# Reordering of the Vector work around products 7, 5, 3 and 4 in the six-schedule batches, with new SBUF tags for two sets of left sums

A Trainium2 kernel in Tile, reviewed for correctness before it was run.

## The reference

~~~python
import numpy as np
import jax
import jax.numpy as jnp
def _softmax(x, axis=-1):
    return jax.nn.softmax(x, axis=axis)
def _gelu(x):
    return jax.nn.gelu(x, approximate=True)
def _silu(x):
    return jax.nn.silu(x)
def _sigmoid(x):
    return jax.nn.sigmoid(x)
def _layernorm(x, axis=-1, eps=1e-05):
    m = jnp.mean(x, axis=axis, keepdims=True)
    v = jnp.var(x, axis=axis, keepdims=True)
    return (x - m) / jnp.sqrt(v + eps)
def _scatter_add(tgt, idx, src, axis=0):
    return tgt.at[idx].add(src)
def _segment_sum(src, seg, n):
    return jax.ops.segment_sum(src, seg, n)
kernel_name = 'mk_xattn_seq_d1_seqx_r2_d3dc25'
def setup_inputs(seed: int=0):
    np.random.seed(seed)
    _w = jnp.asarray
    def _rec_inputs():
        import jax
        import jax.numpy as jnp
        _rk = jax.random.key(seed)
        x = -0.0003929 + 0.9999 * jax.random.normal(jax.random.fold_in(_rk, 1), (8, 512, 1024), jnp.float32)
        _lenS = 512 - jax.random.randint(jax.random.fold_in(_rk, 7), (8,), 0, max(1, 512 // 4) + 1, jnp.int32)
        _lenS2 = 512 - jax.random.randint(jax.random.fold_in(_rk, 8), (8,), 0, max(1, 512 // 4) + 1, jnp.int32)
        _ctx_2048P = jax.random.normal(jax.random.fold_in(_rk, 11), (8, 16, 1024), jnp.float32)
        _ctx_2048c = jax.random.dirichlet(jax.random.fold_in(_rk, 511), 0.3 * jnp.ones((16,), jnp.float32), (8, 512))
        _ctx_2048t = jnp.einsum('bsk,bkd->bsd', _ctx_2048c, _ctx_2048P)
        _ctx_2048t = _ctx_2048t * jax.lax.rsqrt(jnp.mean(jnp.square(_ctx_2048t)) + 1e-12) * 0.953939
        ctx_2048 = 2.81802e-05 + 1.00001 * (_ctx_2048t + 0.3 * jax.random.normal(jax.random.fold_in(_rk, 611), (8, 512, 1024), jnp.float32))
        return (x, ctx_2048)
    x, ctx_2048 = _rec_inputs()
    def _L0_xattn_setup():
        import jax, jax.numpy as jnp
        import numpy as np
        B, C1, C2, N = (8, 512, 512, 1024)
        D = C2 // 8
        key = jax.random.key(seed)
        ks = jax.random.split(key, 8)
        s1 = 1.0 / np.sqrt(C1)
        s2 = 1.0 / np.sqrt(C2)
        return {'x1': jax.random.normal(ks[0], (B, C1, N), jnp.float32), 'x2': jax.random.normal(ks[1], (B, C2, N), jnp.float32), 'Wq': jax.random.uniform(ks[2], (D, C1), jnp.float32, -s1, s1), 'bq': jax.random.uniform(ks[3], (D,), jnp.float32, -s1, s1), 'Wk': jax.random.uniform(ks[4], (D, C2), jnp.float32, -s2, s2), 'bk': jax.random.uniform(ks[5], (D,), jnp.float32, -s2, s2), 'Wv': jax.random.uniform(ks[6], (C1, C2), jnp.float32, -s2, s2), 'bv': jax.random.uniform(ks[7], (C1,), jnp.float32, -s2, s2)}
    _L0_xattn_all = _L0_xattn_setup()
    _L0_xattn_in = {k: v for k, v in _L0_xattn_all.items() if k in ('Wq', 'bq', 'Wk', 'bk', 'Wv', 'bv')}
    del _L0_xattn_all
    return {'x': x, 'ctx_2048': ctx_2048, 'L0_xattn_Wq': _L0_xattn_in['Wq'], 'L0_xattn_bq': _L0_xattn_in['bq'], 'L0_xattn_Wk': _L0_xattn_in['Wk'], 'L0_xattn_bk': _L0_xattn_in['bk'], 'L0_xattn_Wv': _L0_xattn_in['Wv'], 'L0_xattn_bv': _L0_xattn_in['bv']}
def reference(x, ctx_2048, L0_xattn_Wq, L0_xattn_bq, L0_xattn_Wk, L0_xattn_bk, L0_xattn_Wv, L0_xattn_bv):
    import jax
    import jax.numpy as jnp
    def _L0_xattn_ref(x1, x2, Wq, bq, Wk, bk, Wv, bv):
        import jax, jax.numpy as jnp
        import numpy as np
        B, C1, C2, N = (8, 512, 512, 1024)
        D = C2 // 8
        q = jnp.einsum('bcn,dc->bnd', x1, Wq) + bq
        k = jnp.einsum('bcn,dc->bdn', x2, Wk) + bk[:, None]
        v = jnp.einsum('bcn,dc->bdn', x2, Wv) + bv[:, None]
        attn = jax.nn.softmax(jnp.einsum('bnd,bdm->bnm', q, k), axis=2)
        attn_out = jnp.einsum('bcm,bnm->bcn', v, attn)
        return attn_out + x1
    x = _L0_xattn_ref(x, ctx_2048, L0_xattn_Wq, L0_xattn_bq, L0_xattn_Wk, L0_xattn_bk, L0_xattn_Wv, L0_xattn_bv)
    return x
_drawn_inputs = setup_inputs
def setup_inputs(seed=0):
    import zlib
    import numpy as np
    out = dict(_drawn_inputs(seed))
    spreads = {}
    factors = {'L0_xattn_bq': 2.746, 'L0_xattn_bk': 8.0}
    for name, (base, spread) in spreads.items():
        noise = np.random.default_rng([zlib.crc32(name.encode()), seed]).standard_normal(out[name].shape)
        drawn = base * np.exp(spread * noise) if base else spread * noise
        out[name] = jnp.asarray(drawn.astype(out[name].dtype))
    for name, factor in factors.items():
        out[name] = (out[name] * factor).astype(out[name].dtype)
    return out
~~~

## The kernel before

This version passed the check below.

Parts that the change does not touch are left out, as marked.

~~~python
from contextlib import ExitStack
import concourse.bass as bass
import concourse.tile as tile
from concourse import mybir
from concourse.bass import ts
from concourse.bass_isa import ReduceOp
from concourse._compat import with_exitstack
F32 = mybir.dt.float32
AF = mybir.ActivationFunctionType
ALU = mybir.AluOpType
@with_exitstack
def kernel_body(
    ctx: ExitStack,
    tc: tile.TileContext,
    x1: bass.AP,
    x2: bass.AP,
    x2T: bass.AP,
    x1h: bass.AP,
    x2h: bass.AP,
    wqk: bass.AP,
    wvT: bass.AP,
    out: bass.AP,
):
    nc = tc.nc
    P = 128
    B, C, N = x1.shape
    D = 64
    CT = C // P
    H = 512
    MH = N // P // 2
    WARM = 7
    lo, hi = slice(0, D), slice(D, 2 * D)
    const = ctx.enter_context(tc.tile_pool(name="const", bufs=1))
    sb = ctx.enter_context(tc.tile_pool(name="sb", bufs=1))
    dram = ctx.enter_context(
        tc.tile_pool(name="dram", bufs=2, space=bass.MemoryType.DRAM)
    )
    ps_s = ctx.enter_context(
        tc.tile_pool(name="ps_s", bufs=4, space=bass.MemoryType.PSUM)
    )
    ps_a = ctx.enter_context(
        tc.tile_pool(name="ps_a", bufs=1, space=bass.MemoryType.PSUM)
    )
    wqk_sb = const.tile([P, 2, wqk.shape[2]], F32, name="wqk_sb")
# ... lines 45 to 47 left out
    w = {
        k: const.tile([P, 2, C // 2], F32, name=f"w_{k}")
        for k in ("11", "12", "21", "22", "S1", "S2", "S4")
    }
    def load_values():
# ... lines 53 to 55 left out
    def left_sums(a, *ks):
        for k in ks:
            if k == "S3":
                nc.vector.tensor_tensor(a["21"], a["11"], a["21"], ALU.subtract)
                a["S3"] = a["21"]
            elif k == "S4":
                nc.vector.tensor_tensor(a[k], a["12"], a["S2"], ALU.subtract)
            else:
                x, y = {"S1": ("21", "22"), "S2": ("11", "S1")}[k]
                nc.vector.tensor_tensor(a[k], a[x], a[y], ALU.subtract)
    def value_sums(*ks):
        for k in ks:
            out, x, y, op = {
                "S1": ("S1", "21", "22", ALU.add),
                "S2": ("S2", "S1", "11", ALU.subtract),
                "S3": ("21", "11", "21", ALU.subtract),
                "S4": ("S4", "12", "S2", ALU.subtract),
            }[k]
            nc.vector.tensor_tensor(w[out], w[x], w[y], op)
# ... lines 75 to 84 left out
    def load_x(s, x):
        s.x = sb.tile([P, CT, N], F32, tag="x", name=f"x_{s.b}_{x.tensor.name}")
        for c in range(CT):
            nc.sync.dma_start(s.x[:, c, :], x[s.b, ts(c, P), :])
    def load_a(s, *ks):
        for k in ks:
            s.a[k] = sb.tile(
# ... lines 92 to 94 left out
    def sum_a(s, *ks):
        for k in ks:
            if k != "S3":
                s.a[k] = sb.tile([P, MH, C // 2], F32, tag=f"a{k}", name=f"a{k}_{s.b}")
        left_sums(s.a, *ks)
    def copied_s4(s):
        s.a["S4"] = sb.tile([P, MH, C // 2], F32, tag="aS4", name=f"aS4_{s.b}")
        nc.scalar.mul(s.a["S4"], s.a["S2"], -1.0)
    def add_s4(s):
        nc.gpsimd.dma_start(s.a["S4"], x2T[s.b, 0, 1], accum_op=ALU.add)
    def begin_s1(s):
        s.a["S1"] = sb.tile([P, MH, C // 2], F32, tag="aS1", name=f"aS1_{s.b}")
# ... lines 107 to 109 left out
    def negate(s, k):
        if k == "S2":
            s.a[k] = sb.tile([P, MH, C // 2], F32, tag="aS2", name=f"aS2_{s.b}")
# ... lines 113 to 117 left out
    def project(s, nm, w_sb, bank=None):
        if bank:
            ps = ps_a.tile([P, H], F32, tag=bank, name=f"ps_{nm}_{s.b}")
        else:
            ps = ps_s.tile([P, H], F32, tag="s", name=f"ps_{nm}_{s.b}")
# ... lines 123 to 132 left out
    def queries(s, bank=None):
        ps = project(s, "q", wq_sb, bank)
        s.q = sb.tile([P, N], F32, tag="q", name=f"q_{s.b}", bufs=2)
# ... lines 136 to 144 left out
    def keys(s, bank=None):
        ps = project(s, "k", wk_sb, bank)
        s.k = sb.tile([P, H], F32, tag="k", name=f"k_{s.b}")
        nc.scalar.activation(s.k, ps, AF.Identity, bias=bk_sb)
    def scores(s, h, i, bank=None, parts=(slice(0, 512),)):
        if i == 0:
            s.e[h] = sb.tile([P, 2, MH, H], F32, tag=f"e{h}", name=f"e_{s.b}_{h}")
        e = s.e[h]
        name = f"{s.b}_{h}_{i}"
        ps = [
            ps_a.tile([P, H], F32, tag=f"{bank}{g}", name=f"ps_s{bank}{g}_{name}")
            if bank else ps_s.tile([P, H], F32, tag="s", name=f"ps_s{g}_{name}")
# ... lines 157 to 170 left out
    def fold(s, h, i, kind, op):
        e = s.e[h]
        if i == 1:
            s.mx[h] = sb.tile([P, 2, H], F32, tag="fold", name=f"{kind}_{s.b}_{h}", bufs=2)
# ... lines 175 to 183 left out
    def highest(s, h, halves=True):
        if halves:
            fold_halves(s, h, ALU.max)
        s.top[h] = sb.tile([P, H], F32, tag="top", name=f"top_{s.b}_{h}", bufs=2)
# ... lines 188 to 191 left out
    def total_0(s):
        s.mx[0] = f = sb.tile([P, 2, H], F32, tag="fold", name=f"sum_{s.b}_0", bufs=2)
# ... lines 194 to 196 left out
        s.den[0] = sb.tile([P, H], F32, tag="den", name=f"den_{s.b}_0", bufs=2)
        nc.gpsimd.partition_all_reduce(s.den[0], f[:, 0, :], P, ReduceOp.add)
        s.few[0] = sb.tile([D, 2, H // P], F32, tag="fews", name=f"fews_{s.b}", bufs=2)
# ... lines 200 to 202 left out
    def sum_1(s):
        t = s.t["T3"]
        s.mx[1] = sb.tile([P, 2, H], F32, tag="fold", name=f"sum_{s.b}_1", bufs=2)
# ... lines 206 to 210 left out
    def reduce_total(s, h):
        s.den[h] = sb.tile([P, H], F32, tag="den", name=f"den_{s.b}_{h}", bufs=2)
        nc.gpsimd.partition_all_reduce(s.den[h], s.mx[h][:, 0, :], P, ReduceOp.add)
        s.few[h] = sb.tile([P, H // P], F32, tag="few", name=f"few_{s.b}_{h}", bufs=2)
# ... lines 215 to 217 left out
    def invert(s, h):
        few = s.few[h]
        s.row[h] = row = dram.tile([1, H], F32, tag="row", name=f"row_{s.b}_{h}")
# ... lines 221 to 226 left out
    def spread(s, h):
        s.rden[h] = s.den[h]
        queue = nc.sync if s.b >= B - 2 else nc.gpsimd
        queue.dma_start(s.rden[h], s.row[h].broadcast_to([P, H]))
    def shares(s, h):
        invert(s, h)
        spread(s, h)
    def first_exponentials(s, g, i):
        e = s.e[0][:, g, i, :]
        nc.vector.tensor_tensor(e, e, s.top[0], ALU.subtract)
        nc.scalar.activation(e, e, AF.Exp)
    def lower(s, h, i):
        e = s.e[h][:, :, i, :]
        top = s.top[h].unsqueeze(1).to_broadcast([P, 2, H])
        nc.vector.tensor_tensor(e, e, top, ALU.subtract)
    def lowers(s, h, of, to):
        for i in range(of, to):
            lower(s, h, i)
            yield
    def exponential(s, h, i):
        e = s.e[h][:, :, i, :]
        nc.scalar.activation(e, e, AF.Exp)
    def exponentials(s, h, i):
        lower(s, h, i)
        exponential(s, h, i)
    def right_sums(t, k):
# ... lines 253 to 259 left out
    def open_t(s):
        for n in ("T1", "T2"):
            s.t[n] = sb.tile([P, MH, H], F32, tag=f"e{n}", name=f"e{n}_{s.b}")
# ... lines 263 to 265 left out
    def copy_t4(s, parts=(0, 2)):
        if parts[0] == 0:
            s.t["T4"] = sb.tile([P, MH, H], F32, tag="eT4", name=f"eT4_{s.b}")
        t4 = s.t["T4"]
        for i in parts:
            nc.scalar.mul(t4[:, i : i + 2, :], s.t["21"][:, i : i + 2, :], -1.0)
    def add_t4(s):
        t4 = s.t["T4"]
        for i in (0, 2):
            nc.gpsimd.dma_start(t4[:, i : i + 2, :], s.t["T2"][:, i : i + 2, :], accum_op=ALU.add)
# ... lines 276 to 286 left out
    def copy_u6(s, j):
        if j == 0:
            s.tmp[6] = sb.tile([P, 2, H], F32, tag="u6", name=f"uy6_{s.b}")
        nc.scalar.copy(s.tmp[6][:, j, :], s.bank["a", j])
    def copy_u1(s, j):
        if j == 0:
            s.tmp[1] = sb.tile([P, 2, H], F32, tag="y22" if s.six else "yT1", name=f"uy1_{s.b}")
# ... lines 294 to 301 left out
    def parts_6(s, k0):
# ... lines 303 to 311 left out
        s.tmp[6] = sb.tile([P, 2, H], F32, tag="u6", name=f"uy6_{s.b}")
# ... lines 313 to 316 left out
    def keys_parts(s):
        ps = ps_s.tile([P, H], F32, tag="s", name=f"ps_k_{s.b}")
        s.k = sb.tile([P, H], F32, tag="k", name=f"k_{s.b}")
# ... lines 320 to 328 left out
    def sum_y(s, k):
        y = s.y
        if k == "T2":
            for n in ("T1", "T2", "T4"):
                y[n] = sb.tile([P, 2, H], F32, tag=f"y{n}", name=f"y{n}_{s.b}")
# ... lines 334 to 336 left out
    def copy_yt4(s):
        nc.scalar.mul(s.y["T4"], s.y["T2"], -1.0)
    HALVES = left, right = slice(0, H // 2), slice(H // 2, H)
    MULT = {
# ... lines 341 to 344 left out
        5: ("S1", "T1", "a", False),
        3: ("S4", "22", "a", False),
        4: ("22", "T4", "c", False),
    }
    def o_bank(s, bank):
        return {"a": "c", "c": "a"}[bank] if s.b == B - 1 else bank
    def multiply(s, stage, i, left, right, n_k, hook=None, rows=range(2)):
# ... lines 352 to 357 left out
        for j in rows:
            if opens:
                s.bank[bank, j] = ps_a.tile(
# ... lines 361 to 372 left out
            if i in (1, 6, 5):
                if j == 0:
                    s.tmp[i] = sb.tile([P, 2, H], F32, tag=f"u{i}", name=f"u{stage}{i}_{s.b}")
# ... lines 376 to 378 left out
    def multiply_o1(s):
        for j in range(2):
            s.bank["p", j] = ps = ps_s.tile([P, H], F32, tag="s", name=f"ps_o1{j}_{s.b}")
# ... lines 382 to 385 left out
            s.bank["a", j] = a = ps_a.tile([P, H], F32, tag=f"a{j}", name=f"ps_oa{j}_{s.b}_1")
            nc.scalar.copy(a, ps)
    LEFT = (
        ("S3", "11", "21", ALU.subtract),
        ("S2", "S3", "22", ALU.subtract),
        ("S1", "21", "22", ALU.add),
        ("S4", "12", "S2", ALU.add),
    )
    def weave(*streams):
        streams = list(streams)
        while streams:
# ... lines 397 to 406 left out
    LEFT_SUM = (
        ("S3", "21", "11", ALU.subtract),
        ("S2", "22", "S3", ALU.subtract),
        ("S1", "21", "22", ALU.subtract),
        ("S4", "12", "S2", ALU.subtract),
    )
    def left_stream(s, i, x, tag):
        v = {f"{p + 1}{q + 1}": x[:, ts(q, MH // 2), ts(p, P)] for p in range(2) for q in range(2)}
        sums = sb.tile([P, 4, MH // 2, P], F32, tag=tag, name=f"aI{i}_{s.b}")
        s.inner[i] = v
        for z, (k, x, y, op) in enumerate(LEFT_SUM if i in (1, 2) else LEFT):
            v[k] = sums[:, z]
            nc.vector.tensor_tensor(v[k], v[x], v[y], op)
            yield
    def inner_left(s, i, x, tag):
        weave(left_stream(s, i, x, tag))
    def right_stream(s, i, x, *tags):
        half = x.shape[1] // 2
# ... lines 425 to 427 left out
        sums = [sb.tile(shape, F32, tag=t, name=f"eI{i}{t}_{s.b}") for t in tags]
        if i in (1, 2):
            for z, k in enumerate(("T1", "T2", "T4", "T3")):
                v[k] = sums[z // last][:, z % last]
            s.inner[i, "t"], s.inner[i, "m"] = v, sums[-1][:, last - 2 : last]
            for k, x, y, op in (
                ("T3", "22", "12", ALU.add),
                ("T2", "T3", "11", ALU.subtract),
                ("T1", "12", "11", ALU.subtract),
                ("T4", "21", "T2", ALU.subtract),
            ):
                nc.vector.tensor_tensor(v[k], v[x], v[y], op)
# ... lines 440 to 445 left out
        )
        s.inner[i, "t"] = v | {"T1": both[:, 0], "T3": both[:, 1], "T2": t2, "T4": t4}
        yield
        nc.vector.tensor_tensor(t2, both[:, 0], v["22"], ALU.subtract)
# ... lines 450 to 452 left out
    def inner_right(s, i, x, *tags):
        weave(right_stream(s, i, x, *tags))
    def inner_product(s, i, z, ps, opens, *copies):
        ka, kb, _, _ = MULT[z]
# ... lines 457 to 468 left out
    def inner_parts(s, i):
        ks = ("third", "chain") if i in ((1, 6, 7) if s.six else (2, 7)) else ("chain", "third")
        of = {k: ps_s.tile([P, H], F32, tag="s", name=f"ps_i{i}{k}_{s.b}")[:, left] for k in ks}
        return of["chain"], of["third"]
    def left_values(i, k):
        x = w[k]
        inner_w[i] = v = {f"{p + 1}{q + 1}": x[:, q : q + 1, ts(p, P)] for p in range(2) for q in range(2)}
        if i == "o3":
            sums = sb.tile([P, 4, 1, P], F32, tag="aS1", name=f"w_I{k}")
        else:
            sums = const.tile([P, 4, 1, P], F32, name=f"w_I{k}")
# ... lines 480 to 487 left out
    def multiply_573(s):
        s.inner["o7"], s.inner["o3"] = inner_w["o7"], inner_w["o3"]
        a = [ps_a.tile([P, H], F32, tag=f"a{j}", name=f"ps_oa{j}_{s.b}_7") for j in range(2)]
        chain, third = inner_parts(s, "o7")
        d = [ps_s.tile([P, H], F32, tag="s", name=f"ps_od{j}_{s.b}_3") for j in range(2)]
        for j in range(2):
            s.bank["a", j], s.bank["d", j] = a[j], d[j]
        v = sb.tile([P, H], F32, tag="top", name=f"vo73_{s.b}", bufs=2)
        v7, v3, copy = v[:, left], v[:, right], nc.scalar.copy
        u5 = s.tmp[5] = sb.tile([P, 2, H], F32, tag="u5", name=f"uo5_{s.b}")
# ... lines 498 to 518 left out
        for x in ORDER573:
# ... lines 520 to 534 left out
            elif x[0] == 4:
                part, k = divmod(x[1], 2)
                if x[1] == 2:
                    s.bank["last"] = last = ps_a.tile([P, H], F32, tag="c0", name="ps_last")
# ... lines 539 to 542 left out
                nc.tensor.matmul(
                    ps[:, n],
                    w["22"][:, k, ts(j, P)],
                    s.y["T4"][:, k, n],
                    start=part == 1 and k == 0,
                    stop=k == 1,
# ... lines 549 to 566 left out
    def multiply_57(s, hook):
        s.inner["o7"] = inner_w["o7"]
        on, fresh = o_bank(s, "a"), o_bank(s, "c")
        bank = [ps_a.tile([P, H], F32, tag=f"{fresh}{j}", name=f"ps_o{fresh}{j}_{s.b}_7") for j in range(2)]
        s.bank[fresh, 0], s.bank[fresh, 1] = b0, b1 = bank
        chain, third = inner_parts(s, "o7")
        if s.one:
            v = sb.tile([P, H], F32, tag="top", name=f"vo7_{s.b}", bufs=2)[:, left]
        else:
            v = sb.tile([P, 2, H], F32, tag="aI3", name=f"vo7_{s.b}")[:, 0, left]
        s.tmp[5] = sb.tile([P, 2, H], F32, tag="u5", name=f"uo5_{s.b}")
        def plain(i, j, *ks):
            ps, (ka, kb) = s.bank[on, j], (("S1", "T1"), ("S4", "22"))[i == 3]
            for k in ks:
                nc.tensor.matmul(
# ... lines 582 to 610 left out
    def multiply_seeded(s, i, v_tag, hooks={}, bank=None):
        bank = bank or MULT[i][2]
        def fresh(j):
            s.bank[bank, j] = ps = ps_a.tile(
# ... lines 615 to 619 left out
        if v_tag == "top" or s.b == B - 1 and v_tag == "r":
            v = sb.tile([P, H], F32, tag="top", name=f"v{i}_{s.b}", bufs=2)[:, left]
        else:
            v = sb.tile([P, 2, H], F32, tag=v_tag, name=f"v{i}_{s.b}")[:, 0, left]
# ... lines 624 to 626 left out
        def step(z, ps, opens, out=None, of=None):
            inner_product(s, i, z, ps, opens)
            if out is not None:
                nc.scalar.copy(out, of)
            if z in hooks:
                hooks[z]()
        step(1, chain, True, b0[:, left], chain)
        step(7, third, not seeded, v, third)
        if s.six and i == 6:
            s.v6 = v
# ... lines 637 to 658 left out
    def multiply_41(s):
        s.inner["o1"] = inner_w["o1"]
        last = s.b == B - 1
        *inner, four0, four1 = (
            ps_s.tile([P, H], F32, tag="s", name=f"ps_i4{k}_{s.b}")
# ... lines 664 to 666 left out
        c, a = (
            [ps_a.tile([P, H], F32, tag=f"{k}{j}", name=f"ps_o{k}{j}_{s.b}_1") for j in range(2)] for k in (to, grow)
# ... lines 669 to 671 left out
        if last:
            v = sb.tile([P, H], F32, tag="top", name=f"v41_{s.b}", bufs=2)
        else:
            v = sb.tile([P, 2, H], F32, tag="r", name=f"v41_{s.b}")[:, 0]
# ... lines 676 to 685 left out
        else:
# ... lines 687 to 689 left out
            steps = {
                (4, 1): (chain, True, [(f0[0], chain)]),
                (4, 7): (third, not s.six, [(v4, third)]),
                (4, 5): (chain, False, [(f0[1], chain)]),
                (4, 4): (f1[0], False, [(f1[1], chain)]),
# ... lines 695 to 733 left out
    def copy_7(s, j):
        if j == 0:
            s.tmp[7] = sb.tile([P, 2, H], F32, tag="u1", name=f"uy7_{s.b}")
        nc.scalar.mul(s.tmp[7][:, j, :], s.bank["c", j], -1.0)
    def evict_t3(s):
        s.y["T3"] = y = sb.tile([P, 2, H], F32, tag="y12", name=f"yT3_{s.b}")
# ... lines 740 to 747 left out
    RESULT = {"11": ("c", 1), "22": ("c", 5), "12": ("a", None), "21": ("c", 6)}
    def evict_y(s, k):
# ... lines 750 to 754 left out
        s.y[k] = y = sb.tile([P, 2, H], F32, tag=f"y{k}", name=f"y{k}_{s.b}")
# ... lines 756 to 769 left out
    def evict_o(s, k, hook=None, rows=range(2)):
# ... lines 771 to 784 left out
        if add is None:
            o = sb.tile([P, 2, H], F32, tag="u1" if k == "11" else "r", name=f"r{k}_{s.b}")
# ... lines 787 to 790 left out
        else:
            u = s.tmp[add]
            o = sb.tile([P, 2, H], F32, tag="y12", name=f"o{k}_{s.b}") if k == "21" else u
# ... lines 794 to 818 left out
    def copy_first(s, h):
        s.mx[h] = sb.tile([P, 2, H], F32, tag="fold", name=f"sum_{s.b}_{h}", bufs=2)
# ... lines 821 to 825 left out
    def head_queries(s, x_sb, h, n, bank=None):
        if bank:
            ps = ps_a.tile([P, H], F32, tag=bank, name=f"ps_q_{s.b}_{h}")
        else:
            ps = ps_s.tile([P, H], F32, tag="s", name=f"ps_q_{s.b}_{h}")
# ... lines 831 to 839 left out
    def head_keys(s, n, bank):
        ps = ps_a.tile([P, H], F32, tag=bank, name=f"ps_k{bank}_{s.b}")
# ... lines 842 to 850 left out
    def head(s):
        s.q = sb.tile([P, N], F32, tag="q", name=f"q_{s.b}", bufs=2)
        s.k = sb.tile([P, H], F32, tag="k", name=f"k_{s.b}")
        x1_sb = sb.tile([P, CT, N], F32, tag="x", name="x1_head")
        x2_sb = sb.tile([P, 2, MH, H], F32, tag="e1", name="x2_head")
        s.x = x2_sb.rearrange("p t c (h n) -> p c t h n", h=2)
        nc.scalar.dma_start(wqk_sb[:, 0], wqk[0])
        warm = const.tile([P, P], F32, name="warm")
        nc.vector.memset(warm, 0.0)
        ps = ps_a.tile([P, H], F32, tag="a0", name="ps_warm")
# ... lines 861 to 880 left out
        s.mx[0] = f = sb.tile([P, 2, H], F32, tag="fold", name=f"max_{s.b}_0", bufs=2)
# ... lines 882 to 925 left out
        sum_a(s, "S2")
        value_sums("S3")
        for i in range(MH - 1):
            exponentials(s, 1, i)
    def scores_and(n, h, i_bank, bank, project):
        for i in range(MH):
            if n.b == B - 1 and h == 0 and i == 3:
                scores(n, h, i, "a")()
            else:
                scores(n, h, i, bank if i == i_bank else None)()
        return project()
    def nothing():
        pass
    def period(s, n, nn, nnn):
        late = s.b >= 1
        five = late and n is not None
        def first(i, rows=range(2)):
            multiply(s, "y", i, s.a, s.t, MH, rows=rows)
        def second(i):
            if i == 1:
                multiply_o1(s)
            else:
                multiply(s, "o", i, w, s.y, 2)
        def next_queries():
            evict = queries(nn, None if s.six else "c0")
            load_x(nn, x2)
            if late:
                return evict
            evict()
        def next_keys():
            keys(nn)
            if nnn:
                load_x(nnn, x1)
        def scores_0(*sums):
            then = scores_and(n, 0, 1, "c", next_queries if nn else nothing)
            if s.six:
                add_t4(s)
                copy_u6(s, 0)
                copy_u6(s, 1)
                nc.gpsimd.dma_start(s.tmp[6], s.tmp[1], accum_op=ALU.add)
                weave(folds(n, 0, "max", ALU.max), *sums)
                highest(n, 0)
            elif s.b:
                sums_7, = sums
                if nn is None:
                    next(sums_7)
                weave(sums_7, folds(n, 0, "max", ALU.max))
                highest(n, 0)
            return then
        def while_11(j):
            if five and j == 0 and nn:
                exponential(n, 0, 3)
        def while_57(j):
            if nn:
                exponential(n, 1, j)
            elif j == 0:
                exponential(n, 0, 3)
            else:
                exponential(n, 1, 0)
        def early_s2():
            negate(n, "S2")
            add_11(n, "S2")
        if not s.t:
            open_t(s)
        if s.b == 0:
            multiply(s, "y", 1, s.a, s.t, MH, hook=lambda: negate(s, "S3"))
            add_11(s, "S3")
            head_second(s, n)
            half_sums(s, slice(0, 1), "T1", "T2")
            half_sums(s, slice(1, 2), "T1", "T2")
            exponentials(s, 1, MH - 1)
            half_sums(s, slice(2, 3), "T1", "T2")
            copied_s4(s)
            add_s4(s)
            copy_t4(s)
            half_sums(s, slice(3, 4), "T1", "T2")
            fold(s, 0, 3, "sum", ALU.add)
            load_a(n, "11")
            weave(left_stream(s, 5, s.a["S1"], "i2"))
            first(2)
            total(s, 0)
            evict_y(s, "11")
            more_keys = keys_parts(n)
            more_keys(0, 1, 2, 3)
            load_x(nn, x1)
            parts_6(s, 0)
            parts_6(s, 2)
            sum_e(s, "T3")
            weave(right_stream(s, 5, s.t["T1"], "y21", "u5"))
            total_1(s)
            add_t4(s)
            load_a(n, "21", "22")
            scores_0()
            shares(s, 0)
            weave(left_stream(s, 7, s.a["S3"], "yT4"), right_stream(s, 7, s.t["T3"], "yT1", "yT2"))
            complete_5 = multiply_seeded(s, 5, "r")
            value_sums("S4")
            weave(left_stream(s, 3, s.a["S4"], "aI3"), right_stream(s, 3, s.t["22"], "eT1"))
            complete_5()
            complete_7 = multiply_seeded(s, 7, "y12")
            fold(n, 0, 1, "max", ALU.max)
            complete_7()
            copy_7(s, 0)
            fold(n, 0, 2, "max", ALU.max)
            fold(n, 0, 3, "max", ALU.max)
            highest(n, 0)
            shares(s, 1)
            complete_3 = multiply_seeded(s, 3, "r", {7: lambda: copy_7(s, 1)}, "c")
            join_67(s)
            evict_y(s, "22")
            weave(left_values("o7", "21"))
            lower(n, 0, 0)
            lower(n, 0, 1)
            complete_3()
            evict_t3(s)
            weave(left_stream(s, 4, s.a["22"], "a12"), right_stream(s, 4, s.t["T4"], "eT2"))
            scale_y(s, "11", "T3", "22")
        else:
            complete_1 = multiply_seeded(s, 1, "y11", {4: lambda: copied_s4(s)} if s.b > 1 else {2: lambda: exponential(s, 1, 3)})
            early = s.b > 1 and n is not None
            complete_1()
            sum_e(s, *(("T2 of T3",) if s.six else ("T2",) if early else ("T1", "T2")))
            if s.six:
                end_t1(s)
            sums_5 = (
                left_stream(s, 5, s.a["S1"], "i2"),
                right_stream(s, 5, s.t["T1"], "aI3", "y21") if s.six else right_stream(s, 5, s.t["T1"], "y21", "u1"),
            )
            sums_7 = right_stream(s, 7, s.t["T3"], "yT1", "yT2")
            if not early:
                sum_t3(s, 0)
                if n:
                    sum_t3(s, 2)
                else:
                    t3 = s.t["T3"][:, 2:4, :]
                    nc.vector.tensor_tensor(t3, t3, s.t["22"][:, 2:4, :], ALU.add)
            if s.six:
                add_s4(s)
            if n:
                for leave in s.leave:
                    leave()
            if n and not early:
                invert(s, 0)
            if s.b > 1 and not s.six:
                add_s4(s)
            if s.six:
                weave(left_stream(s, 6, s.a["S2"], "i2"), right_stream(s, 6, s.t["T2"], "yT2", "y21"))
            else:
                if s.b == 1:
                    weave(sums_5[0], left_values("o1", "11"))
                if n and nn is None:
                    next(sums_5[1])
                    weave(sums_5[0])
                weave(*sums_5)
            if n is None:
                invert(s, 0)
                spread(s, 0)
                weave(left_stream(s, 7, s.a["S3"], "yT4"))
            complete_2 = multiply_seeded(
                s, 2, "yT1" if s.six else "y22", {5: lambda: copy_u1(s, 0), 4: lambda: copy_u1(s, 1)}
            )
            if n is None:
                copy_t4(s)
                add_t4(s)
                inner_left(s, 4, s.a["22"], "a12")
            if s.b > 1:
                total_1(s)
            complete_2()
            evict_y(s, "11")
            if early:
                invert(s, 0)
            if s.six:
                multiply_seeded(s, 6, "top", {6: lambda: copy_t4(s, (0,)), 4: lambda: copy_t4(s, (2,))})
            else:
                if n:
                    copy_t4(s)
                    add_t4(s)
                first(6)
            if s.six:
                weave(left_stream(s, 7, s.a["S3"], "yT4"), sums_7)
            else:
                if n:
                    weave(left_stream(s, 7, s.a["S3"], "yT4"))
                if s.b == 1:
                    sum_a(s, "S4")
                    total_1(s)
            if n:
                if nn is None:
                    spread(s, 0)
                evict_q = scores_0(*(sums_5 if s.six else (sums_7,)))
                if nn:
                    spread(s, 0)
            if n is None:
                weave(sums_7, left_stream(s, 3, s.a["S4"], "aI3"))
            if s.six:
                complete_7 = multiply_seeded(s, 7, "y12", {6: evict_q})
            else:
                complete_5 = multiply_seeded(s, 5, "top", {6: evict_q} if five and nn else {}, "a")
            if n and nn is None:
                weave(left_stream(s, 3, s.a["S4"], "aI3"))
            if s.six:
                inner_left(s, 4, s.a["22"], "a12")
                complete_7()
            else:
                complete_5()
            if s.b > 1:
                shares(s, 1)
            if n is None:
                for leave in s.leave:
                    leave()
            if n:
                sums_3 = right_stream(s, 3, s.t["22"], "eT1")
                next(sums_3)
                if s.b == 1:
                    shares(s, 1)
                weave(*([left_stream(s, 3, s.a["S4"], "yT2" if s.six else "aI3")] if nn else []), sums_3)
                lower(n, 0, 0)
            else:
                inner_right(s, 3, s.t["22"], "eT1")
            hooks = {}
            if s.six:
                complete_5 = multiply_seeded(s, 5, "r", {7: lambda: copy_7(s, 0), 6: lambda: copy_7(s, 1)}, "a")
                join_67(s)
                complete_5()
                evict_y(s, "22")
            else:
                complete_7 = multiply_seeded(s, 7, "y12")
                complete_7()
                hooks[7] = lambda: copy_7(s, 1)
                copy_7(s, 0)
            if n:
                hooks |= {6: lambda: exponential(n, 0, 0), 4: lambda: exponential(n, 0, 1)}
            if n:
                lower(n, 0, 1)
            if n and nn is None:
                scale_y(s, "11")
                inner_right(s, "o1", s.y["11"], "i2")
            complete_3 = multiply_seeded(s, 3, "r", hooks, "c")
            if n is None:
                scale_y(s, "11")
                inner_right(s, "o1", s.y["11"], "i2")
            if n is None:
                right_4 = right_stream(s, 4, s.t["T4"], "eT2")
                next(right_4)
            if s.six:
                lower(n, 0, 2)
            else:
                join_67(s)
                evict_y(s, "22")
            if n is None:
                weave(right_4)
            sums_4 = [right_stream(s, 4, s.t["T4"], "eT2")]
            if not s.six:
                sums_4.insert(0, left_stream(s, 4, s.a["22"], "a12"))
            if n:
                weave(*sums_4)
            complete_3()
            evict_t3(s)
        if n:
            if s.b:
                load_a(n, "11")
            if nn is None:
                load_x(n, x1)
            if nn:
                scores_and(n, 1, 2, "a", nothing)
            else:
                scores(n, 1, 0)()
                scores(n, 1, 1)()
                third = scores(n, 1, 2, "a")
                third(0)
                scores(n, 1, 3)()
                third(1)
            if s.b == 0:
                exponential(n, 0, 0)
            if nn:
                if s.b:
                    begin_s1(n)
                    end_s1(n)
                next_keys()
        if five and nn is None:
            scale_y(s, "T3")
            fold(n, 1, 1, "max", ALU.max)
            sum_y(s, "T2")
            fold(n, 1, 2, "max", ALU.max)
        elif five:
            scale_y(s, "11")
            weave(
                right_stream(s, "o1", s.y["11"], "i2"),
                in_turn(singly(lambda: scale_y(s, "T3")), folds(n, 1, "max", ALU.max, 2)),
            )
            sum_y(s, "T2")
            fold(n, 1, 2, "max", ALU.max)
            scale_y(s, "22")
        else:
            if late:
                scale_y(s, "T3", "22")
            sum_y(s, "T2")
            if s.b == 0:
                sum_y(s, "T1")
        hooks = {}
        if s.b == 0:
            hooks = {6: lambda: exponential(n, 0, 1), 4: lambda: copy_first(n, 0)}
        if five:
            fold(n, 1, 3, "max", ALU.max)
            products = multiply_41(s)
            next(products)
            highest(n, 1)
            sums_o7 = right_stream(s, "o7", s.y["T3"], "eT1")
            next(sums_o7)
            next(products, None)
            if nn:
                copy_yt4(s)
            if s.six:
                exponential(n, 0, 2)
            if nn is None:
                begin_s1(n)
                end_s1(n)
        elif late:
            weave(multiply_41(s))
        else:
            multiply_seeded(s, 4, "r", hooks)()
            begin_s1(n)
            end_s1(n)
        if n:
            load_a(n, "12")
        if nn:
            load_a(nn, "21", "22")
        evict_y(s, "21")
        scale_y(s, "21")
        if five and nn:
            nc.gpsimd.dma_start(s.y["T4"], s.y["21"], accum_op=ALU.add)
        if n is None:
            sum_y(s, "T1")
        if five:
            if nn is None:
                scale_y(s, "22")
            sum_y(s, "T1")
            weave(
                in_turn(lowers(n, 0, 2 + s.six, MH), lowers(n, 1, 0, 2)),
                sums_o7,
            )
        if s.b == 0:
            add_tile(n, 0, 1)
            sum_y(s, "T4")
        if n is None:
            sum_y(s, "T4")
            inner_right(s, "o7", s.y["T3"], "eT1")
        if s.b == 0:
            second(1)
        if s.b == 0:
            exponentials(n, 0, 2)
            lower(n, 0, 3)
            add_tile(n, 0, 2)
            inner_right(s, "o7", s.y["T3"], "eT1")
            weave(folds(n, 1, "max", ALU.max))
            highest(n, 1)
            inner_left(n, 1, n.a["11"], "i2")
        second(6)
        if s.b == 0:
            exponential(n, 0, 3)
        if five and not s.six:
            exponential(n, 0, 2)
        if s.b == 0:
            negate(n, "S3")
        elif n:
            add_x1(s, "21")
        else:
            nc.gpsimd.dma_start(s.x[:, 2:4, 0:H], s.tmp[6], accum_op=ALU.add)
        second(2)
        if n is None:
            weave(left_values("o3", "S4"))
        evict_o(s, "11", while_11 if n else None)
        if s.b == 0:
            add_tile(n, 0, 3)
            add_x1(s, "21")
        if n:
            if five:
                sums_1 = left_stream(n, 1, n.a["11"], "i2")
                next(sums_1)
                weave(
                    sums_1,
                    singly(lambda: lower(n, 1, 2), *([] if nn else [lambda: sum_y(s, "T4")]), lambda: lower(n, 1, 3)),
                )
        if n is None:
            inner_right(s, "o3", s.y["22"], "eT2")
            multiply_573(s)
        elif late:
            complete_7 = multiply_57(s, while_57)
            if five:
                if nn is None:
                    exponential(n, 1, 1)
                exponential(n, 1, 2)
                exponential(n, 1, 3)
                early_s2()
        else:
            complete_7 = multiply_57(s, lambda j: early_s2() if j else None)
            add_11(n, "S3")
            exponentials(n, 1, 0)
        if n is None:
            pass
        elif late:
            if s.six:
                sums_n1 = right_stream(n, 1, n.e[0][:, 0], "yT2", "yT1")
                next(sums_n1)
            complete_7()
        else:
            complete_7()
        if n:
            leave = evict_o(s, "22")
        if five:
            open_t(n)
            if nn:
                if not n.six:
                    sum_e(n, "T1")
                sum_t3(n, 0)
                sum_t3(n, 2)
                if n.six:
                    begin_t1(n)
        if five and not n.six:
            leave()
        if s.b == 0:
            exponentials(n, 1, 1)
            exponentials(n, 1, 2)
        if n:
            weave(
                in_turn(
                    sums_n1 if s.six else right_stream(n, 1, n.e[0][:, 0], "yT1", "yT2"),
                    singly(*([lambda: lower(n, 1, 3)] if s.b == 0 else [])),
                    right_stream(n, 2, n.e[0][:, 1], "eT4"),
                ),
                left_stream(n, 2, n.a["12"], "aI3" if n.b > 1 else "aS4"),
            )
            last = evict_o(s, "12")
            if five:
                negate(n, "S3")
                add_11(n, "S3")
            n.leave = [last, leave] if n.six else [last] if five else [leave, last]
            second(4)
            if five:
                total_0(n)
            else:
                total(n, 0)
            evict_o(s, "21")
        else:
            finish(s)
    inner_w = {}
    states = [Batch(b) for b in range(B)] + [None, None, None]
    with tc.manual_schedule():
        head(states[0])
        for b in range(B):
            period(*states[b : b + 4])
_OUT = (8, 512, 1024)
def kernel(x, ctx_2048, L0_xattn_Wq, L0_xattn_bq, L0_xattn_Wk, L0_xattn_bk, L0_xattn_Wv, L0_xattn_bv):
    import numpy as _np
    import concourse.bacc as _bacc
    import concourse.tile as _tile
# ... lines 1382 to 1398 left out
    for name, a in laid.items():
        a = _np.ascontiguousarray(a)
        arrays[f"in_{name}_dram"] = a
        args.append(nc.dram_tensor(f"in_{name}_dram", a.shape, mybir.dt.from_np(a.dtype), kind="ExternalInput").ap())
    args.append(nc.dram_tensor("out_0_dram", _OUT, F32, kind="ExternalOutput").ap())
# ... lines 1404 to 1408 left out
~~~

## The change

In the batches with `s.six`, the Vector engine should prepare the operand sums of product 3 while the tensor engine is still in product 7, instead of preparing the left sums of product 4 there. `complete_7()` and `shares(s, 1)` move behind those sums, and `lower(n, 0, 1)` moves ahead of product 5. The left sums of product 3 go to tag `a12`, so they no longer wait for product 7's readers of `yT2`. The left sums of product 4 are made later, in tag `aI3`, which is free after product 5.

~~~diff
--- before.py
+++ after.py
@@ -1122,14 +1122,11 @@
             else:
                 complete_5 = multiply_seeded(s, 5, "top", {6: evict_q} if five and nn else {}, "a")
             if n and nn is None:
                 weave(left_stream(s, 3, s.a["S4"], "aI3"))
-            if s.six:
-                inner_left(s, 4, s.a["22"], "a12")
-                complete_7()
-            else:
+            if not s.six:
                 complete_5()
-            if s.b > 1:
+            if s.b > 1 and not s.six:
                 shares(s, 1)
             if n is None:
                 for leave in s.leave:
                     leave()
@@ -1137,14 +1134,18 @@
                 sums_3 = right_stream(s, 3, s.t["22"], "eT1")
                 next(sums_3)
                 if s.b == 1:
                     shares(s, 1)
-                weave(*([left_stream(s, 3, s.a["S4"], "yT2" if s.six else "aI3")] if nn else []), sums_3)
+                weave(*([left_stream(s, 3, s.a["S4"], "a12" if s.six else "aI3")] if nn else []), sums_3)
+                if s.six:
+                    complete_7()
+                    shares(s, 1)
                 lower(n, 0, 0)
             else:
                 inner_right(s, 3, s.t["22"], "eT1")
             hooks = {}
             if s.six:
+                lower(n, 0, 1)
                 complete_5 = multiply_seeded(s, 5, "r", {7: lambda: copy_7(s, 0), 6: lambda: copy_7(s, 1)}, "a")
                 join_67(s)
                 complete_5()
                 evict_y(s, "22")
@@ -1154,9 +1155,9 @@
                 hooks[7] = lambda: copy_7(s, 1)
                 copy_7(s, 0)
             if n:
                 hooks |= {6: lambda: exponential(n, 0, 0), 4: lambda: exponential(n, 0, 1)}
-            if n:
+            if n and not s.six:
                 lower(n, 0, 1)
             if n and nn is None:
                 scale_y(s, "11")
                 inner_right(s, "o1", s.y["11"], "i2")
@@ -1173,13 +1174,10 @@
                 join_67(s)
                 evict_y(s, "22")
             if n is None:
                 weave(right_4)
-            sums_4 = [right_stream(s, 4, s.t["T4"], "eT2")]
-            if not s.six:
-                sums_4.insert(0, left_stream(s, 4, s.a["22"], "a12"))
             if n:
-                weave(*sums_4)
+                weave(left_stream(s, 4, s.a["22"], "aI3" if s.six else "a12"), right_stream(s, 4, s.t["T4"], "eT2"))
             complete_3()
             evict_t3(s)
         if n:
             if s.b:
~~~

## The check

The check is the build for the chip, then a run in the instruction-level simulator with its race detector on. The run must end, and the outputs must be finite and agree with the reference within bounds. The ways it can end:

A. it passes
B. a data race: two accesses to the same memory (SBUF, PSUM or DRAM) that nothing orders, a PSUM bank conflict among them
C. a semaphore race: a wait that different increments can meet, or an increment or clear that is not ordered with a wait and can change what the wait sees
D. deadlock or hang: instructions wait on each other for ever, whether the build finds the cycle, the simulator stops, or the run times out
E. NaN or inf turns up in an output or on the way
F. wrong values: finite, but they differ from the reference by more than the check allows
G. a read of memory that was never written or still holds another tile's data, or an access out of bounds
H. the build refuses the kernel: no space, an operand or instruction that the hardware rules do not allow, or a check of the builder such as low-precision accumulation
I. the chip stops the program with an error

## The review, before the run

Only `s.six` batches change. On the tensor engine their order stays 1, 2, 6, 7, 5, 3, 4. The pool `sb` has `bufs=1`, so each tag without its own `bufs` has one slot. The bodies of `multiply_seeded`, `join_67` and `begin_t1` are partly hidden, so some links below are inferred.

**Moved tags**
- `a12`: `left_stream(s, 3, s.a["S4"], "a12")` needs 4·2·128 = 1024 floats, as does the a12 tile (4·256). The old holder `s.a["12"]` is last read by product 2. `load_a(n, "12")` comes after product 3. Safe.
- `aI3`: it holds right sums of product 5 (`right_stream(s, 5, s.t["T1"], "aI3", "y21")`). The left sums of 4 are written after products 5 and 3 are issued. The left sums for `n`'s product 2 follow product 4. Safe.
- `yT2`: one user fewer; `sum_y(s, "T2")` now follows product 7's sums. Safe.
- `y12`: v of product 7 lives until `complete_7()`, and `evict_t3` takes the tag later. Safe.
- `shares(s, 1)` still precedes the scaling of y. `lower(n, 0, 1)` still precedes its `exponential` hook in product 3. Safe.

**Tag `eT1`, least trusted**
`open_t` puts `s.t["T1"]` in tag `eT1`. Product 5 reads that tile directly: `right_stream` keeps quadrant views of it in `s.inner[5, "t"]`, and inner steps 1, 2 and 3 use quadrants 11, 21 and 22.

`right_stream(s, 3, s.t["22"], "eT1")` asks for a new tile in the same slot (2048 floats, the size of T1). Its first write is the Vector instruction issued by `next(sums_3)`. That write must wait until product 5 has read T1 for the last time. In a non-six batch product 5 comes earlier in the code. In a six batch it comes later.

The old code survived this. `complete_7()` stood ahead of `next(sums_3)` on the Vector queue, so product 5 needed nothing behind the blocked write. Vector only idled until product 5 ended.

In the new code `complete_7()` stands behind `next(sums_3)` and the weave. The chain is then:
1. Vector: the first write of `sums_3` waits for product 5's last read of T1, including inner step 3 with quadrant 22.
2. Tensor: inner step 3 accumulates onto the right half of b0. That half is first filled by ScalarE's copy of `chain` after inner step 5 (the visible table of `multiply_41` shows the pattern: `(4, 5): (chain, False, [(f0[1], chain)])`).
3. ScalarE: that copy sits behind the hook `6: lambda: copy_7(s, 1)` in the same queue.
4. `copy_7(s, 1)` reads `s.bank["c", 1]`, which `complete_7` must first finish by adding v. That is a Vector addition on PSUM; GpSimd has no PSUM access, as the Trainium skill's page "PSUM — Partial Sum Buffer" states.
5. `complete_7` is on Vector, behind step 1.

This is a closed cycle over three engines. It needs no odd timing and arises in the first six batch. `complete_7()` ahead of `next(sums_3)` would open it.

The way out would be for the scheduler to lift `complete_7` over the blocked write. The body runs under `with tc.manual_schedule():`, and the hand weaving of streams and hooks makes sense only if each engine keeps code order. A strict global order would already have refused the old code, so order per engine fits best.

**Other classes**
- Races: Tile derives the waits, and no manual synchronization is touched.
- PSUM: `copy_7` still follows `complete_7` in the code, so values would be right if it ran. Product 5 goes to bank `a`, product 7 to bank `c`.
- Numerics: same operations on the same operands.
- Space: no new tag and no larger tile.

Chances: A 0.27, B 0.01, C 0.01, D 0.66, E 0.01, F 0.02, G 0.01, H 0.01, I 0.00.

Forecast: D.

## The result

The version deadlocked.

~~~text
DeadlockException: Deadlock detected!
Tile eI3eT1_2_1538 (needed by I-1539, InstTensorTensor from kernel.py::444) is waiting for a slot of tag 'eT1' of pool 'sb' (bufs=1); all of that tag's slots are held by eT1_2_1279.
Tile x_5_in_x1_dram_1668 (needed by I-1669, InstDMACopy from kernel.py::88) is waiting for a slot of tag 'x' of pool 'sb' (bufs=1); all of that tag's slots are held by x_4_in_x2_dram_1481.
If the tiles on a line above must be live at the same time, raise bufs= for their tag or give some of them another tag.
  line 1402, in kernel: with _tile.TileContext(nc) as tc:
~~~

## The repair

A later version passed the same check. Against the failing version:

~~~diff
--- before.py
+++ after.py
@@ -1125,19 +1125,19 @@
                 weave(left_stream(s, 3, s.a["S4"], "aI3"))
             if not s.six:
                 complete_5()
             if s.b > 1 and not s.six:
                 shares(s, 1)
             if n is None:
                 for leave in s.leave:
                     leave()
             if n:
-                sums_3 = right_stream(s, 3, s.t["22"], "eT1")
+                sums_3 = right_stream(s, 3, s.t["22"], "eT2" if s.six else "eT1")
                 next(sums_3)
                 if s.b == 1:
                     shares(s, 1)
                 weave(*([left_stream(s, 3, s.a["S4"], "a12" if s.six else "aI3")] if nn else []), sums_3)
                 if s.six:
                     complete_7()
                     shares(s, 1)
                 lower(n, 0, 0)
             else:
@@ -1170,19 +1170,19 @@
                 next(right_4)
             if s.six:
                 lower(n, 0, 2)
             else:
                 join_67(s)
                 evict_y(s, "22")
             if n is None:
                 weave(right_4)
             if n:
-                weave(left_stream(s, 4, s.a["22"], "aI3" if s.six else "a12"), right_stream(s, 4, s.t["T4"], "eT2"))
+                weave(left_stream(s, 4, s.a["22"], "aI3" if s.six else "a12"), right_stream(s, 4, s.t["T4"], "eT1" if s.six else "eT2"))
             complete_3()
             evict_t3(s)
         if n:
             if s.b:
                 load_a(n, "11")
             if nn is None:
                 load_x(n, x1)
             if nn:
                 scores_and(n, 1, 2, "a", nothing)
@@ -1222,19 +1222,19 @@
                 sum_y(s, "T1")
         hooks = {}
         if s.b == 0:
             hooks = {6: lambda: exponential(n, 0, 1), 4: lambda: copy_first(n, 0)}
         if five:
             fold(n, 1, 3, "max", ALU.max)
             products = multiply_41(s)
             next(products)
             highest(n, 1)
-            sums_o7 = right_stream(s, "o7", s.y["T3"], "eT1")
+            sums_o7 = right_stream(s, "o7", s.y["T3"], "eT2" if s.six else "eT1")
             next(sums_o7)
             next(products, None)
             if nn:
                 copy_yt4(s)
             if s.six:
                 exponential(n, 0, 2)
             if nn is None:
                 begin_s1(n)
                 end_s1(n)
~~~

## Which parts matter

Each of these was run through the same check:

- only the part of the repair at lines 1134 to 1134 (from `sums_3 = right_stream(s, 3, s.t["22"], "eT1")`) of the failing version: passed the check
- only the part of the repair at lines 1179 to 1179 (from `weave(left_stream(s, 4, s.a["22"], "aI3" if s.six else "a12"), right_s`) of the failing version: deadlocked, as before
- only the part of the repair at lines 1231 to 1231 (from `sums_o7 = right_stream(s, "o7", s.y["T3"], "eT1")`) of the failing version: deadlocked, as before

## Why

**The fault.** The change moves `complete_7()` and `shares(s, 1)` behind `next(sums_3)` in the six batches, while `sums_3` still asks for tag `eT1`:

`sums_3 = right_stream(s, 3, s.t["22"], "eT1")`

The message names batch 2. Batches without `s.six` issue the same code as before, so batch 2 is a six batch.

**Order in the code.**
1. `open_t` for batch 2, called in period 1, makes the holder `eT1_2_1279`. This is `s.t["T1"]`.
2. In period 2, products 6 and 7 are issued.
3. `next(sums_3)` issues the waiter's first write, into `eI3eT1_2_1538`.
4. The weave and `complete_7()` follow.
5. Product 5 follows. It reads T1 last, through the quadrant views kept in `s.inner[5, "t"]`; inner step 3, for example, uses "22".

The waiter therefore stands before the holder's last readers. The version before had that order too and passed, so the order alone is not fatal. It also means that one engine can run ahead of another engine's earlier code here.

**The cycle.** The Vector queue stops at step 3 until product 5 has read T1. Product 5 carries the hooks `{7: lambda: copy_7(s, 0), 6: lambda: copy_7(s, 1)}`, ScalarE instructions that read product 7's bank `c`. `complete_7()`, which finishes product 7, now sits behind the stopped write. ScalarE waits there, and product 5's later copies out of PSUM sit behind it in the same queue. Before the change `complete_7()` was ahead of `next(sums_3)`, so product 5 needed nothing from the stopped queue.

**The second line of the message is a consequence.** Period 2 has `nn` = 4 and `nnn` = 5. `load_x(nn, x2)` makes the holder. `keys(nn)` reads it, later than product 3. `load_x(nnn, x1)` then needs the slot. The keys' matmuls stand behind product 5 on the tensor engine, so the slot is never released.

**The repair.** Line 1134 alone passed, so it is the cure. In tag `eT2` the earlier holder is T2. Its visible users are the "T2 of T3" sum, `right_stream(s, 6, s.t["T2"], ...)` with product 6, and the DMA of `add_t4`. All stand before `next(sums_3)`, and none needs `complete_7()`. The slot comes free, Vector reaches `complete_7()`, and product 5 runs. The circular wait is removed, not hidden.

Lines 1179 and 1231, each run alone, deadlocked as before, and 1134 passed without them. They are neither needed nor enough for the cure. They put the right sums of product 4 into `eT1`, free after product 5, and move `o7` out of that tag. A gain in time is likely but not shown.

With 1134 alone, the right sums of 4 in `eT2` still make Vector wait for product 3 while `complete_3()` stands behind them. That passed: product 3's visible hooks need only `lower(n, 0, 0)` and `lower(n, 0, 1)`, which are ahead.

**Not settled.** The rest of `multiply_seeded` and the body of `complete_7` are left out. That `complete_7` runs on Vector, and which ScalarE or tensor instruction of product 5 is the first to wait, are therefore inferred, and no run separates `complete_7()` from `shares(s, 1)`. Keeping `complete_7()` ahead of `next(sums_3)` was not run in the new order.

## On a chip

The build stops, so no program reaches a chip. Issued with these waits it would hang there too: the Trainium skill's page "PSUM — Partial Sum Buffer" gives ScalarE and VectorE strict FIFO queues, so `complete_7`, inferred to run on Vector, could not pass the stopped write.

## The review in hindsight

The forecast was right, and it named both tiles: T1 in `eT1` and the right sums of product 3. The deciding step was "In the new code `complete_7()` stands behind `next(sums_3)` and the weave", set against the old order, in which the same slot wait did no harm because `complete_7()` was ahead of it. Asking why the old code survived separated a mere stall from a cycle. The main way out, a scheduler that lifts `complete_7` over the blocked write, was set aside because the body runs under `with tc.manual_schedule():`. A strict global order was excluded because it would have refused the old code.

Some links went further than the visible lines. That `complete_7` is a Vector addition was inferred, since its body is left out. Only step 3's "22" can be read in the `MULT` shown, so the quadrants given for inner steps 1 and 2 were inferred. The chain was also pinned to hook 6, though hook 7 with `copy_7(s, 0)` comes first and may already be the one that waits. None of these changes the result. The cure it offered, `complete_7()` ahead of `next(sums_3)`, was not tried in the changed version by any run above; the repair that passed gave `sums_3` another tag.

## What to carry to other kernels

When a drain or completion step moves behind the first write of a tile in a one-slot tag, find the last reader of the tile that holds the slot, and list what that reader needs from the engine that will be waiting. Where each engine keeps code order, as under `tc.manual_schedule()`, a slot wait that was only a stall becomes a cycle once something the reader needs, hooks on other engines included, is queued behind the waiting write. Here a tag whose holder's visible users all come earlier, and need nothing from behind the waiting write, broke the cycle, as the run of that one line showed; in another kernel, check both points for the new tag.
